# A change to a kernel

A Trainium2 kernel in raw Bass. Each change is traced through the code before it is run; then its result is given, and at the end why.

## The kernel

This version passes the check below. Parts that the changes do not touch are left out, as marked.

~~~python
import math
from contextlib import ExitStack
import concourse.bass as bass
from concourse import mybir
F32 = mybir.dt.float32
BF16 = mybir.dt.bfloat16
F16 = mybir.dt.float16
I32 = mybir.dt.int32
ALU = mybir.AluOpType
ACT = mybir.ActivationFunctionType
AX_X = mybir.AxisListType.X
RMAX = bass.bass_isa.ReduceOp.max
P = 128
TPG = 4
GPC = 4
TPC = TPG * GPC
SPC = 2
TPS = TPC // SPC
SW = 76
TWIN = 11
UT = 11
UPP = 8
DVE_TILES = (5,)
CPP = 5
UW = 104
D3 = 96
RANGES = 3
HR = 33
HB = 14
KR = 5
OHS = P + 2
LR = 15
GB = 14
SLACK = 40
WIDE = 512
D = 32
MUL = 8
HID = 64
WN = 4 * MUL * MUL
DM = 8 * MUL
ALPHA = 0.25
C110 = 1.0 / 3.0 ** 0.5
SI_SCALE = 1.0 / MUL ** 0.5
EPS = 1e-5
def gnn_program(nc, x_d, src_d, dst_d, first_d, efT_d, sh_d, w1_d, b1_d, w2_d, si_d, out_d):
    n_out = out_d.shape[0]
    NPAD = x_d.shape[0]
    NP = NPAD // P
    CHUNKS = src_d.shape[0]
    TILES = CHUNKS * TPC
    GROUPS = CHUNKS * GPC
    WIDES = -(-(n_out + SW) // WIDE)
    SUMW = WIDES * WIDE
    NC = P
    SKIPS = -(-NP * D // WIDE)
    PAIRS = CHUNKS // 2
    PT = CPP * TPC + UPP * UT
    PATTERNS = -(-TILES // PT)
    U = PATTERNS * UPP
    DT = U * UT
    CG = (TILES - DT) // TPC
    LAST = TILES - UPP * UT
    REGULAR = (PATTERNS - 1) * PT
    RW = HR * TWIN
    LW = -(-RANGES * RW // 4) * 4
    RISE = n_out / CHUNKS
    NG = NP // GB
    HBS = NP // HB
    SPLITS = 2
    SC = NP // SPLITS
    SHARES = UT - 1
    HPC = GPC // 2
# ... lines 73 to 75 left out
    def dve_evicts(i):
        return len(DVE_TILES) * (i // UT) + sum(t < i % UT for t in DVE_TILES)
    def act_evicts(i):
        return i - dve_evicts(i)
    def chunk_tile(n):
        return n // CPP * PT + n % CPP * TPC
    def unit_tile(u):
        return (u // UPP * PT + CPP * TPC if u < U - UPP else LAST) + u % UPP * UT
    SRC_LOADS = sum(1 + (unit_tile(n * UPP) % TPC != 0) + ((unit_tile(n * UPP) + UPP * UT) % TPC != 0)
                    for n in range(PATTERNS))
    def chunk_turn(n):
        return U * (n + 1) // CG
    def chunks_of(u):
        return [n for n in range(CG) if chunk_turn(n) == u]
    def last_chunk_of(g):
        return CHUNKS - 1 if g == NG - 1 else min(CHUNKS - 1, math.ceil((GB * P * (g + 1) + SLACK) / RISE) - 1)
    def turn_of(g):
        tiles = TPC * (last_chunk_of(g) + 1)
        unit = max(u for u in range(U) if unit_tile(u) < tiles)
        chunk = max(n for n in range(CG) if chunk_tile(n) < tiles)
        return max(unit + 2, chunk_turn(chunk) + 1)
    groups_at = {turn_of(g): g for g in range(NG)}
    assert len(groups_at) == NG
    def tile_of(slot):
        return slot // 2 + slot % 2 * TPS
    def slot_of(tile):
        return tile % TPS * 2 + tile // TPS
    def counted_tiles(row):
        return (row[:, 0:REGULAR].rearrange("p (n q) -> p n q", q=PT)[:, :, CPP * TPC:PT], row[:, LAST:TILES])
    def counted_places(t):
        return t[:, 0:DT - UPP * UT].rearrange("p (n q) -> p n q", q=UPP * UT), t[:, DT - UPP * UT:DT]
    ctx = ExitStack()
    with ctx:
        def sb(name, shape, dt=F32):
            return ctx.enter_context(nc.sbuf_tensor(name, shape, dt))
        def sem(name):
            return ctx.enter_context(nc.semaphore(name))
        y_d = nc.dram_tensor("scaled_x_table", (NPAD, D), F32).ap()
        x1_d = nc.dram_tensor("x1_table", (NPAD, D), F32).ap()
        x_sb = sb("x_sb", [P, NP, D])
        CW = HR * RANGES * P // 2
        room = [sb(f"room{k}", [P, CW]) for k in range(2)]
        z_sb, q_sb = (t[:, 0:NC * D].rearrange("p (c f) -> p c f", f=D) for t in room)
# ... lines 119 to 121 left out
        root = sb("root", [P, NP])
        dinv = sb("dinv", [P, NP])
        mean = sb("mean", [P, NP])
        var = sb("var", [P, NP])
        std = sb("std", [P, NP])
        x1T = [t[:, NC * D + TILES:NC * D + TILES + WIDE] for t in room]
        z_row = sb("z_row", [P, GB, D])
        z_sq = sb("z_sq", [P, GB, D])
# ... lines 130 to 148 left out
        lane_f = sb("lane_f", [P, WIDE])
# ... lines 150 to 166 left out
        sh = [sb(f"sh{k}", [P, TPC, 4]) for k in range(2)]
# ... lines 168 to 173 left out
        def staged(at, shape):
            size = 1
            for d in shape:
                size *= d
            names = "abc"[:len(shape)]
            return stage[:, at:at + size].rearrange(f"p ({' '.join(names)}) -> p {' '.join(names)}",
                                                    **dict(zip(names, shape)))
# ... lines 181 to 188 left out
        near_lanes = sb("near_lanes", [P, LW], F16)
# ... lines 190 to 213 left out
        blocks = q_sb[:, 0:NP, :]
# ... lines 215 to 222 left out
        ps = ctx.enter_context(nc.psum_tensor("ps", [P, 8, 512], F32))
        ps_w = [ps[:, 2 * b:2 * b + 2, :].rearrange("p a (t n) -> p (a t) n", t=2) for b in range(2)]
        ps_h2 = ps[:, 4, :]
        ps_bank = [[ps[:, 2 * b + m, :] for m in range(2)] for b in range(2)]
        ps_pair = ps[:, 6, 0:SPC * SW].rearrange("p (s w) -> p s w", s=SPC)
        ps_xt, ps_si = ps[:, 4, :], ps[:, 0, :]
        ps_mlane = [ps[:, 5 + 2 * b, 0:SW] for b in range(2)]
        ps_sh = [ps[:, 5 + 2 * b, 128:128 + 4 * TPC].rearrange("p (t m) -> p t m", m=4) for b in range(2)]
        ps_sum = [ps[0:m, 7 - l, 0:SPC * SW].rearrange("p (s w) -> p s w", s=SPC) for l, m in enumerate((D, DM))]
        ps_rows = [ps[:, 7 - l, 0:GB * D] for l in range(2)]
        ps_wide = [ps[0:m, 7 - l, :] for l, m in enumerate((D, DM))]
        ps_ring = [ps[:, RANGES * b:RANGES * (b + 1), 0:RW] for b in range(2)]
        ps_dense = ps[:, 6, 0:D3]
        ps_unit = ps[0:D3, 7, 0:UW]
        ps_pos = ps[:, 7, P:P + U]
        ps_low = ps[:, 7, 0:P]
# ... lines 239 to 278 left out
        s_mlane = sem("s_mlane")
        s_shp = sem("s_shp")
# ... lines 281 to 289 left out
        s_dacc = sem("s_dacc")
# ... lines 291 to 297 left out
        s_edge = [sem(f"s_edge{k}") for k in range(2)]
# ... lines 299 to 301 left out
        s_acc = [sem(f"s_acc{l}") for l in range(2)]
# ... lines 303 to 306 left out
        s_tr = [sem(f"s_tr{l}") for l in range(2)]
        s_ld = [sem(f"s_ld{l}") for l in range(2)]
        s_node = [sem(f"s_node{l}") for l in range(2)]
        s_last = [sem(f"s_last{l}") for l in range(2)]
        s_var = [sem(f"s_var{l}") for l in range(2)]
# ... lines 312 to 323 left out
        s_ft = sem("s_ft")
        s_prod = sem("s_prod")
        s_red = sem("s_red")
        s_msg = sem("s_msg")
        s_out = sem("s_out")
        def blocks_of(t, g):
            return t[:, g * GB:(g + 1) * GB, :]
        x_flat = x_sb[:].rearrange("p h f -> p (h f)")
        def skip_pieces(q):
            return [(c, min(P, NP * D - c)) for c in range(q * WIDE, min(NP * D, (q + 1) * WIDE), P)]
        block = ctx.enter_context(nc.Block())
        rows_at = {last_chunk_of(g) + 3: g for g in range(NG - 1)}
# ... lines 336 to 390 left out
            def load_edges(n):
                k = n % 2
                if n >= 2:
                    sp.wait_ge(s_msg, 2 * (n - 1))
                sp.dma_start(efT[k][:], efT_d[n]).then_inc(s_edge[k], 16)
                sp.dma_start(sh[k][:], sh_d[n]).then_inc(s_edge[k], 16)
# ... lines 397 to 442 left out
            def place(made, cols, base, pattern):
                pool.wait_ge(s_pool_c, made)
                pool.affine_select(out=places[:, cols], in_=places[:, cols], compare_op=ALU.not_equal, fill=1.0, base=base,
                                   pattern=pattern, channel_multiplier=1).then_inc(s_pool_c, 1)
# ... lines 447 to 493 left out
        def _(act):
            def clear_sums(layer):
                act.activation(sumT[layer], zero_b[0:sumT[layer].shape[0], 0:1].to_broadcast([sumT[layer].shape[0], SUMW]),
                               ACT.Copy).then_inc(s_zero, 1)
# ... lines 498 to 514 left out
            def middle_part():
                act.wait_ge(s_rest, 1)
                act.activation(table[:, :, D:2 * D], blocks, ACT.Copy).then_inc(s_mid_part, 1)
            def evict(u, t):
                i = u * UT + t
                act.wait_ge(s_count, i + 1)
                if t == 0 and u == 1:
                    act.wait_ge(s_low_part, 1)
                elif t == 0 and u >= 2:
                    act.wait_ge(s_evict, act_evicts(UT * (u - 1)))
                    act.wait_ge(s_apply, u - 1)
                act.activation(counts[u % 2][:, :, t * TWIN:(t + 1) * TWIN].rearrange("p (r h) w -> p r h w", r=RANGES),
                               ps_ring[i % 2].rearrange("p r (h w) -> p r h w", w=TWIN),
                               ACT.Copy).then_inc(s_evict, 1)
            def take_rows(u):
                act.wait_ge(s_apply, u + 1)
                if u >= 1:
                    act.wait_ge(s_placed, u)
                    act.wait_ge(s_dsb, u)
                act.activation(rows_u[:], ps_dense, ACT.Copy).then_inc(s_dsb, 1)
            def deviations(layer, g):
                cut = slice(g * GB, (g + 1) * GB)
                act.wait_ge(s_var[layer], g + 1)
                act.activation(std[:, cut], var[:, cut], ACT.Sqrt, bias=eps[:], scale=1.0 / D).then_inc(s_std[layer], 1)
            def all_deviations(layer):
                act.wait_ge(s_last[layer], 1)
                act.wait_ge(s_std[layer], NG - 1)
                act.activation(std[:], var[:], ACT.Sqrt, bias=eps[:], scale=1.0 / D).then_inc(s_std[layer], 1)
# ... lines 543 to 553 left out
            all_deviations(0)
            act.wait_ge(s_tr[0], NG)
            clear_sums(1)
            for q in range(SKIPS):
                parts_of = skip_pieces(q)
                act.wait_ge(s_xt, q + 1)
                act.activation(x1T[q % 2][0:parts_of[-1][1], 0:P * len(parts_of)], ps_xt[0:parts_of[-1][1], 0:P * len(parts_of)],
                               ACT.Copy).then_inc(s_xtc, 1)
                act.wait_ge(s_si, q + 1)
                if q == 0:
                    act.wait_ge(s_table[1], 16 * NG)
                a, b = parts_of[0][0], sum(parts_of[-1])
                act.activation(x_flat[:, a:b], ps_si[:, 0:b - a], ACT.Copy).then_inc(s_sic, 1)
            def rectify(q):
                act.wait_ge(s_h, q + 1)
                if q >= 2:
                    act.wait_ge(s_w, 2 * (q - 1))
                act.activation(hT[q % 2][:], ps_h2, ACT.Relu, bias=b1[:]).then_inc(s_relu, 1)
            def scalars(n):
                k = n % 2
                act.wait_ge(s_g[1][k], 16 * TPC * (n // 2 + 1))
                if n >= 2:
                    act.wait_ge(s_prod, 2 * GPC * (n - 1))
                act.activation(feat[k][:, :, 0::2, :], xg[k][:, :, 0:MUL].unsqueeze(2).to_broadcast([P, TPC, 2, MUL]),
                               ACT.Copy).then_inc(s_scal, 1)
                act.activation(vec[k][:].rearrange("p t m i -> p t i m"),
                               xg[k][:, :, MUL:D].rearrange("p t (i m) -> p t i m", m=3), ACT.Copy).then_inc(s_scal, 1)
            def harmonics(n):
                k = n % 2
                act.wait_ge(s_edge[k], 32 * (n // 2) + 32)
                if n >= 2:
                    act.wait_ge(s_msg, 2 * (n - 1))
                act.activation(ps_sh[k].rearrange("p (t q) m -> p t q m", q=SPC),
                               sh[k][:].rearrange("p (q t) m -> p t q m", q=SPC), ACT.Copy).then_inc(s_shp, 1)
            act.wait_ge(s_win, 128)
            act.wait_ge(s_w2x, 11)
            act.wait_ge(s_b2, 9)
            act.wait_ge(s_mlane, 2)
            harmonics(0)
            late = {n + 1: g for n, g in rows_at.items()}
            for n in range(CHUNKS):
                rectify(HPC * n)
                scalars(n)
                if n + 1 < CHUNKS:
                    harmonics(n + 1)
                rectify(HPC * n + 1)
                if n in late:
                    deviations(1, late[n])
            all_deviations(1)
        @block.tensor
        def _(pe):
# ... lines 605 to 609 left out
            for n in range(CHUNKS):
# ... lines 611 to 615 left out
                if n % 4 == 3:
                    mm.then_inc(s_tmm, 1)
            pe.wait_ge(s_near, 1)
            all_near = pe.value_load(near[0:1, 0:1], min_val=0, max_val=1)
# ... lines 620 to 639 left out
            def wait_sums_bank():
                if chunks_in[0]:
                    pe.wait_ge(s_acc[0], SPC * chunks_in[0])
                if units_in[0]:
                    pe.wait_ge(s_dacc, units_in[0])
                if groups_out[0]:
                    pe.wait_ge(s_ld[0], groups_out[0])
            def window_sums(n):
                k = n % 2
                pe.wait_ge(s_g[0][k], 16 * TPC * (n // 2 + 1))
                pe.wait_ge(s_oh[0], n + 1)
                wait_sums_bank()
                chunks_in[0] += 1
                for t in range(TPC):
                    mm = pe.matmul(ps_sum[0][:, t // TPS, :], xg[k][:, t, :], oh[0][k][:, t, :],
                                   start=(t % TPS == 0), stop=(t % TPS == TPS - 1))
                mm.then_inc(s_sum[0], 1)
            def message_sums(n, tiles=range(TPS)):
                k = n % 2
                if tiles[0] == 0:
                    pe.wait_ge(s_msg, 2 * n + 2)
                    pe.wait_ge(s_oh[1], n + 1)
                    if n >= 1:
                        pe.wait_ge(s_acc[1], SPC * n)
                for t in tiles:
                    mm = pe.matmul(ps_pair, msg[k][:, SPC * t:SPC * (t + 1), :].rearrange("p s f -> p (s f)"), oh[1][k][:, t::TPS, :],
                                   start=(t == 0), stop=(t == TPS - 1))
                if tiles[-1] == TPS - 1:
                    mm.then_inc(s_sum[1], 1)
            def wide_sums(layer, rows, n, landed):
                HALVES = TPC // 2
                with pe.Fori(0, WIDES) as v:
                    if layer == 0:
                        pe.wait_ge(*landed)
                    else:
                        pe.wait_ge(s_msg, 2 * n + 2)
                    for m in range(HALVES):
                        pe.wait_ge(s_woh[layer], n * (WIDES * HALVES) + v * HALVES + m + 1)
                        for t in range(2):
                            row = 2 * m + t if layer == 0 else slot_of(2 * m + t)
                            mm = pe.matmul(ps_wide[layer], rows[:, row, :], wide_oh[layer][:, t, :],
                                           start=(m == 0 and t == 0), stop=(m == HALVES - 1 and t == 1))
                        mm.then_inc(s_wmm[layer], 1)
                pe.wait_ge(s_wmm[layer], (n + 1) * (WIDES * HALVES) + 1)
                pe.sem_inc(s_sum[layer], 1)
            def sums_to_rows(layer, g, gathered, dense):
                pe.wait_ge(s_acc[layer], SPC * gathered)
                if layer == 0:
                    pe.wait_ge(s_dacc, dense)
                    groups_out[0] += 1
                if g >= 1:
                    pe.wait_ge(s_ld[layer], g)
                for b in range(GB):
                    col = (g * GB + b) * P
                    mm = pe.matmul(ps_rows[layer][:, b * D:(b + 1) * D], sumT[layer][:, col:col + P],
                                   parts[0:D3, :] if layer == 0 else places[:], start=True, stop=True)
                mm.then_inc(s_tr[layer], 1)
            def count_tile(i):
                pe.wait_ge(s_spread, i + 1)
                if i >= 2:
                    if (i - 2) % UT in DVE_TILES:
                        pe.wait_ge(s_evict_d, dve_evicts(i - 1))
                    else:
                        pe.wait_ge(s_evict, act_evicts(i - 1))
                for r in range(RANGES):
                    mm = pe.matmul(ps_ring[i % 2][:, r, :], ohlow[:, i % LR, 0:P], spread[i % KR][:, r * RW:(r + 1) * RW],
                                   start=True, stop=True)
                mm.then_inc(s_count, 1)
            def apply_counts(u, share):
                if share == 0:
# ... lines 710 to 719 left out
                if share == SHARES - 1:
                    mm.then_inc(s_apply, 1)
            def place_unit(u):
                pe.wait_ge(s_dsb, u + 1)
                pe.wait_ge(s_place, u + 1)
                wait_sums_bank()
                units_in[0] += 1
                pe.matmul(ps_unit, rows_u[:], place_u[:], start=True, stop=True).then_inc(s_placed, 1)
# ... lines 728 to 740 left out
            def pick_rows(tile):
                pe.wait_ge(s_ohs, tile * 2 + 3)
                pe.matmul(ps_low, ohlow[:, 0, 0:P], ident_b[:], start=True, stop=True).then_inc(s_turned, 1)
                pe.wait_ge(s_turnedc, tile + 1)
                for j in range(HBS):
                    if j >= 4:
                        pe.wait_ge(s_pick, tile * (2 * HBS) + 2 * (j - 4) + 1)
                    for v in range(3):
                        mm = pe.matmul(ps_piece[j], ohlowT, table[:, j * HB:(j + 1) * HB, v * D:(v + 1) * D],
                                       start=(v == 0), stop=(v == 2))
                    mm.then_inc(s_piece, 1)
# ... lines 752 to 784 left out
            for q in range(SKIPS):
# ... lines 786 to 793 left out
                for b, (c, w) in enumerate(skip_pieces(q)):
                    mm = pe.matmul(ps_si[:, b * P:b * P + w], x1T[q % 2][0:w, b * P:(b + 1) * P], si[0:w, 0:w],
                                   start=True, stop=True)
                mm.then_inc(s_si, 1)
            pe.wait_ge(s_sic, SKIPS)
            def hidden_pair(n, k, m, edges, first):
                if m == 0:
                    pe.wait_ge(s_edge[k], edges)
                if not first:
                    pe.wait_ge(s_relu, HPC * n + m)
                pe.matmul(ps_h2, w1[:, 2 * m:2 * m + 2, :].rearrange("p g h -> p (g h)"), efT[k][:],
                          start=True, stop=True).then_inc(s_h, 1)
            def weights(n, j, first=False):
                if not first:
                    pe.wait_ge(s_prod, 2 * (GPC * n + j - 1))
                for v in range(2):
                    pe.matmul(ps_bank[j % 2][v], ones_b[:],
                              b2p[:].rearrange("p h f -> p (h f)"), start=True, stop=False)
                pe.wait_ge(s_relu, HPC * n + j // 2 + 1)
                for v in range(2):
                    t = j % 2 * 2 + v
                    mm = pe.matmul(ps_bank[j % 2][v], hT[j // 2][:, t * P:(t + 1) * P],
                                   w2t[:].rearrange("p h c o i -> p (h c o i)"), start=False, stop=True)
                mm.then_inc(s_w, 1)
            def message_rows(n):
                return msg[n % 2]
            def chunk(n, k, edges, at, sums, done=None, pieces=1):
                hidden_pair(n, k, 0, edges, at == 0)
                weights(n, 0, at == 0)
                weights(n, 1, at == 0)
                hidden_pair(n, k, 1, edges, False)
                if done is not None:
                    sums_to_rows(1, done, n - 1, 0)
                elif at and pieces == 2:
                    sums(n - 1, range(0, TPS // 2))
                weights(n, 2)
                weights(n, 3)
                if done is not None:
                    pe.wait_ge(s_ld[1], done + 1)
                    sums(n - 1)
                elif at and pieces == 2:
                    sums(n - 1, range(TPS // 2, TPS))
                elif at:
                    sums(n - 1)
            with pe.If(all_near == 1):
                for n in range(CHUNKS):
                    chunk(n, n % 2, 32 * (n // 2) + 32, n,
                          message_sums, rows_at.get(n), 2)
                message_sums(CHUNKS - 1)
                sums_to_rows(1, NG - 1, CHUNKS, 0)
            with pe.Else():
                for k in range(2):
                    chunk(k, k, 32, k, lambda m: wide_sums(1, message_rows(m), m, None))
                with pe.Fori(1, PAIRS) as i:
# ... lines 848 to 853 left out
        def _(dve):
            steps = [0]
            def step(ins):
                steps[0] += 1
                ins.then_inc(s_dve_c, 1)
                dve.wait_ge(s_dve_c, steps[0])
# ... lines 860 to 862 left out
            dve.tensor_tensor(rel_b[:].rearrange("p (m t) -> p m t", t=TPS), dst_i[:].rearrange("p (m t) -> p m t", t=TPS),
                              first_of.to_broadcast([P, CHUNKS * SPC, TPS]), ALU.subtract).then_inc(s_rel, 1)
            dve.wait_ge(s_pool_c, 1)
            step(dve.tensor_copy(lane_f[:], lane_i[:]))
            step(dve.tensor_copy(lane[:], lane_f[:, 0:NC].unsqueeze(2).to_broadcast([P, NC, TPC])))
            dve.wait_ge(s_rel, 2)
            def tile_one_hots(i):
                if i >= 4:
                    dve.wait_ge(s_tmm, i - 3)
                dve.tensor_tensor(oht[:, i % 4],
                                  rel_tile[:, 4 * TPC * i:4 * TPC * (i + 1)].rearrange("p (n t) -> p n t", t=TPC).unsqueeze(
                                      2).to_broadcast([P, 4, TWIN, TPC]),
                                  lane[:, 0:TWIN, :].unsqueeze(1).to_broadcast([P, 4, TWIN, TPC]),
                                  ALU.is_equal).then_inc(s_toh, 1)
# ... lines 877 to 917 left out
            def halves(t, k):
                return t[:, 2048 * k:2048 * (k + 1)].rearrange("p (c t) -> p c t", t=TPC)
            def degree_one_hots(i, k, n):
                cols = slice(n * TPC, n * TPC + TPC) if isinstance(n, int) else bass.ds(n * TPC, TPC)
                for v, m, oht in ((hi, NP, ohhi), (lo, NC, ohlo)):
                    dve.tensor_tensor(halves(oht, k)[:, 0:m, :], v[:, cols].unsqueeze(1).to_broadcast([P, m, TPC]),
                                      lane[:, 0:m, :], ALU.is_equal).then_inc(s_doh, 1)
# ... lines 925 to 1024 left out
            def tiles(t, first, count):
                if isinstance(first, int):
                    return t[:, first:first + count]
                return t[:, bass.ds(first, count)]
            def one_hots(layer, n):
                k = n % 2
                if n >= 2:
                    dve.wait_ge(s_sum[layer], n - 1)
                a = chunk_tile(n) if layer == 0 else n * TPC
                spans_of = near_lanes[:, 0:SW] if layer == 0 else ps_mlane[k]
                if layer == 1:
                    dve.wait_ge(s_shp, n + 1)
                dve.tensor_tensor(oh[layer][k], rel_b[:, a:a + TPC].unsqueeze(2).to_broadcast([P, TPC, SW]),
                                  spans_of.unsqueeze(1).to_broadcast([P, TPC, SW]),
                                  ALU.is_equal).then_inc(s_oh[layer], 1)
            def load_bases(tile):
                at = tile // TPG
                _, found = nc.values_load_multi_w_load_instructions(
                    first_i[0:1, at:at + GPC], engines=[mybir.EngineType.DVE], min_val=0, max_val=n_out,
                    skip_runtime_bounds_check_because="the first edges of spans point to nodes 0 to n_out, the padding's")
                return found[::GPC // SPC]
            def add_sums(n, bases):
                dve.wait_ge(s_sum[1], n + 1)
                if n:
                    dve.wait_ge(s_acc[1], SPC * n)
                for v in range(SPC):
                    at = bass.ds(bases[v], SW)
                    part = slice(v * DM, (v + 1) * DM)
                    dve.tensor_tensor(sumT_all[part, at], sumT_all[part, at], ps_pair[part, v, :],
                                      ALU.add).then_inc(s_acc[1], 1)
            def add_wide_sums(layer, n, reduced=None, of=None):
                HALVES = TPC // 2
                dsts, first = (dst_f, n * TPC) if of is None else of
                chain = (1 + 2 * WIDES) * n
                if layer == 1:
                    dve.wait_ge(s_red, reduced)
                dve.wait_ge(s_wadd[layer], chain)
                dve.tensor_copy(wide_lane, lane_f[:]).then_inc(s_wadd[layer], 1)
                with dve.Fori(0, WIDES) as v:
                    dve.wait_ge(s_wadd[layer], chain + 2 * v + 1)
                    for m in range(HALVES):
                        made = n * (WIDES * HALVES) + v * HALVES + m
                        dve.wait_ge(s_wmm[layer], made + 1)
                        dve.tensor_tensor(wide_oh[layer], tiles(dsts, first + 2 * m, 2).unsqueeze(2).to_broadcast([P, 2, WIDE]),
                                          wide_lane.unsqueeze(1).to_broadcast([P, 2, WIDE]),
                                          ALU.is_equal).then_inc(s_woh[layer], 1)
                    dve.wait_ge(s_woh[layer], made + 1)
                    dve.tensor_scalar(wide_lane, wide_lane, float(WIDE), None,
                                      ALU.add).then_inc(s_wadd[layer], 1)
                    dve.wait_ge(s_wmm[layer], made + 2)
                    at = bass.ds(v * WIDE, WIDE)
                    dve.tensor_tensor(sumT_all[0:(D, DM)[layer], at], sumT_all[0:(D, DM)[layer], at], ps_wide[layer], ALU.add).then_inc(s_wadd[layer], 1)
                dve.wait_ge(s_wadd[layer], chain + 2 * WIDES + 1)
                dve.sem_inc(s_acc[layer], SPC)
            def link(layer, ins):
                links[layer] += 1
                ins.then_inc(s_node[layer], 1)
                return links[layer]
            links = [0, 0]
            def spread_over(t, g):
                return t[:, g * GB:(g + 1) * GB].unsqueeze(2).to_broadcast([P, GB, D])
            def fetch_rows(layer, g, z):
                dve.wait_ge(s_tr[layer], g + 1)
                rows = ps_rows[layer].rearrange("p (h f) -> p h f", f=D)
                if layer == 0:
                    dve.tensor_tensor(z, rows, spread_over(dinv, g), ALU.mult).then_inc(s_ld[0], 1)
                    dve.wait_ge(s_ld[0], g + 1)
                    dve.wait_ge(s_node[0], link(0, dve.tensor_tensor(z, z, blocks_of(x_sb, g), ALU.add)))
                else:
                    dve.wait_ge(s_sic, SKIPS)
                    dve.tensor_tensor(z, rows, blocks_of(x_sb, g), ALU.add).then_inc(s_ld[1], 1)
            def centre(layer, g, z):
                cols = slice(g * GB, (g + 1) * GB)
                if layer == 1:
                    dve.wait_ge(s_ld[1], g + 1)
                dve.wait_ge(s_node[layer], link(layer, dve.tensor_reduce(mean[:, cols], z, AX_X, ALU.add)))
                dve.wait_ge(s_node[layer], link(layer, dve.scalar_tensor_tensor(
                    out=z, in0=spread_over(mean, g), scalar=-1.0 / D, in1=z, op0=ALU.mult, op1=ALU.add)))
                dve.wait_ge(s_node[layer], link(layer, dve.tensor_tensor(z_sq[:], z, z, ALU.mult)))
                return dve.tensor_reduce(var[:, cols], z_sq[:], AX_X, ALU.add)
            def scale(layer, g, z, made):
                cols = slice(g * GB, (g + 1) * GB)
                dve.wait_ge(s_std[layer], made)
                dve.wait_ge(s_node[layer], link(layer, dve.reciprocal(root[:, cols], std[:, cols])))
                to = x_sb if layer == 0 else q_sb
                dve.tensor_tensor(blocks_of(to, g), z, spread_over(root, g), ALU.mult).then_inc(s_row[layer], 1)
            def normalise(layer, buffer):
                links[layer] = 0
                dve.wait_ge(s_std[layer], NG - 1)
                for g in range(NG):
                    fetch_rows(layer, g, blocks_of(buffer, g))
                    last = centre(layer, g, blocks_of(buffer, g))
                    dve.wait_ge(s_node[layer], link(layer, last))
                dve.sem_inc(s_last[layer], 1)
                for g in range(NG):
                    scale(layer, g, blocks_of(buffer, g), NG)
            def rest_of_high_part():
                dve.wait_ge(s_high_part, 1)
                dve.wait_ge(s_table[0], 16 * SPLITS)
                dve.tensor_tensor(blocks, blocks, table[:, :, 0:D], ALU.subtract).then_inc(s_rest, 1)
            def low_part():
                dve.wait_ge(s_mid_part, 1)
                dve.tensor_tensor(table[:, :, 2 * D:D3], blocks, table[:, :, D:2 * D],
                                  ALU.subtract).then_inc(s_low_part, 1)
            def spread_tile(i):
                if i >= KR:
                    dve.wait_ge(s_count, i - KR + 1)
                dve.tensor_scalar(ohlow[:, i % LR, 0:P + 1], low_lanes[:, :, 0:43], low[:, i:i + 1], None,
                                  ALU.is_equal).then_inc(s_ohlow, 1)
                dve.tensor_scalar(spread[i % KR], near_lanes[:], key[:, i:i + 1], None, ALU.is_equal).then_inc(s_spread, 1)
            def evict(u, t):
                i = u * UT + t
                dve.wait_ge(s_count, i + 1)
                if u >= 2:
                    dve.wait_ge(s_apply, u - 1)
                dve.tensor_copy(counts[u % 2][:, :, t * TWIN:(t + 1) * TWIN].rearrange("p (r h) w -> p r h w", r=RANGES),
                                ps_ring[i % 2].rearrange("p r (h w) -> p r h w", w=TWIN)).then_inc(s_evict_d, 1)
            gathered_adds, dense_adds, bases = [0], [0], []
            def wait_adds():
                if gathered_adds[0]:
                    dve.wait_ge(s_acc[0], gathered_adds[0])
                if dense_adds[0]:
                    dve.wait_ge(s_dacc, dense_adds[0])
            def load_unit_bases(u):
                _, bases = nc.values_load_multi_w_load_instructions(
                    unit_first[0:1, u:u + 4], engines=[mybir.EngineType.DVE], min_val=0, max_val=n_out,
                    skip_runtime_bounds_check_because="the first edges of tiles point to nodes 0 to n_out, the padding's")
                return bases
            def place_of(u):
                if u >= 1:
                    dve.wait_ge(s_placed, u)
                dve.tensor_scalar(place_u[:], lane_f[:, 0:UW], pos[:, u:u + 1], None, ALU.is_equal).then_inc(s_place, 1)
            def add_unit(u):
                if u % 4 == 0:
                    bases[:] = load_unit_bases(u)
                dve.wait_ge(s_placed, u + 1)
                wait_adds()
                at = bass.ds(bases[u % 4], UW)
                dve.tensor_tensor(sumT_all[0:D3, at], sumT_all[0:D3, at], ps_unit, ALU.add).then_inc(s_dacc, 1)
                dense_adds[0] += 1
            def add_gathered(n, bases):
                dve.wait_ge(s_sum[0], n + 1)
                for v in range(SPC):
                    wait_adds()
                    at = bass.ds(bases[v], SW)
                    dve.tensor_tensor(sumT_all[0:D, at], sumT_all[0:D, at], ps_sum[0][:, v, :],
                                      ALU.add).then_inc(s_acc[0], 1)
                    gathered_adds[0] += 1
            def clear_pads(k):
                dve.memset(counts[k][:, :, UT * TWIN:P], 0.0).then_inc(s_pads, 1)
# ... lines 1175 to 1259 left out
                    with dve.Fori(0, TPC) as t:
                        add_picked_rows(m, t)
                    add_wide_sums(0, m + CG, of=(dst_c, m * TPC))
                dve.sem_inc(s_dacc, U)
                normalise(0, z_sb)
            dve.wait_ge(s_zero, 2)
            for b in range(2):
                dve.tensor_copy(ps_mlane[b], lane_f[:, 0:SW]).then_inc(s_mlane, 1)
            dve.wait_ge(s_mlane, 2)
            def features(n, k, landed, first):
                dve.wait_ge(s_g[1][k], landed)
                dve.wait_ge(s_shp, n + 1)
                if not first:
                    dve.wait_ge(s_prod, 2 * GPC * n)
                    dve.wait_ge(s_ft, 2 * n)
                dve.tensor_tensor(dots[:], xg[k][:, :, MUL:D].rearrange("p t (i m) -> p t i m", m=3),
                                  ps_sh[k][:, :, 1:4].unsqueeze(2).to_broadcast([P, TPC, MUL, 3]),
                                  ALU.mult).then_inc(s_ft, 1)
                dve.wait_ge(s_ft, 2 * n + 1)
                dve.tensor_reduce(feat[k][:, :, 1, :], dots[:], AX_X, ALU.add).then_inc(s_ft, 1)
            def products(n, k, j, first):
                g = GPC * n + j
# ... lines 1282 to 1286 left out
                dve.tensor_tensor(
# ... lines 1288 to 1290 left out
                    .to_broadcast([P, TPG, 3, MUL, MUL]),
                    ALU.mult).then_inc(s_prod, 1)
                dve.tensor_tensor(
                    prod[b][:, :, 3:6],
                    ps_w[b][:, :, 3 * MUL * MUL:].rearrange("p t (o i) -> p t o i", o=MUL).unsqueeze(2)
                    .to_broadcast([P, TPG, 3, MUL, MUL]),
                    vec[k][:, cut].unsqueeze(3).to_broadcast([P, TPG, 3, MUL, MUL]),
                    ALU.mult).then_inc(s_prod, 1)
            def reduce_products(n, k, j):
                g = GPC * n + j
                dve.wait_ge(s_prod, 2 * g + 2)
                dve.tensor_reduce(
                    msg[k][:, TPG * j:TPG * (j + 1), 2 * MUL:DM],
                    prod[j % 2].rearrange("p t c o i -> p t (c o) i"),
                    AX_X, ALU.add).then_inc(s_red, 1)
            def messages(n, k):
                dve.wait_ge(s_red, GPC * n + GPC)
                dve.tensor_tensor(msg[k][:, :, 4 * MUL:DM], msg[k][:, :, 4 * MUL:DM],
                                  ps_sh[k][:, :, 0:1].to_broadcast([P, TPC, 4 * MUL]), ALU.mult).then_inc(s_msg, 1)
                dve.tensor_tensor(msg[k][:, :, 0:3 * MUL].rearrange("p t (m o) -> p t m o", m=3),
                                  msg[k][:, :, 2 * MUL:3 * MUL].unsqueeze(2).to_broadcast([P, TPC, 3, MUL]),
                                  ps_sh[k][:, :, 1:4].unsqueeze(3).to_broadcast([P, TPC, 3, MUL]),
                                  ALU.mult).then_inc(s_msg, 1)
            def edge_chunk(n, k, landed, at, near_sums, done=None):
                first = at == 0
                features(n, k, landed, first)
                dve.wait_ge(s_ft, 2 * n + 2)
                dve.wait_ge(s_scal, 2 * n + 2)
                if at >= 2:
                    dve.wait_ge(s_sum[1], n - 1)
                if near_sums and at >= 1:
                    bases = load_bases(TPC * (n - 1))
                for j in range(GPC):
                    products(n, k, j, first and j < 2)
                    if near_sums and j == 0:
                        one_hots(1, n)
                    if j >= 1:
                        reduce_products(n, k, j - 1)
                    if not near_sums and j == 1 and at >= 1:
                        add_wide_sums(1, n - 1, GPC * n + 1)
                    if done is not None and j == 2:
                        fetch_rows(1, done, blocks_of(z_sb, done))
                    if near_sums and j == 3 and at >= 1 and done is None:
                        add_sums(n - 1, bases)
                reduce_products(n, k, GPC - 1)
                messages(n, k)
                if done is not None:
                    add_sums(n - 1, bases)
            with dve.If(all_near == 1):
                for n in range(CHUNKS):
                    edge_chunk(n, n % 2, 16 * TPC * (n // 2 + 1), n, True, rows_at.get(n))
                    if n in rows_at:
                        centre(1, rows_at[n], blocks_of(z_sb, rows_at[n])).then_inc(s_var[1], 1)
                    if n - 2 in rows_at:
                        scale(1, rows_at[n - 2], blocks_of(z_sb, rows_at[n - 2]), rows_at[n - 2] + 1)
                add_sums(CHUNKS - 1, load_bases(TPC * (CHUNKS - 1)))
                fetch_rows(1, NG - 1, blocks_of(z_sb, NG - 1))
                centre(1, NG - 1, blocks_of(z_sb, NG - 1)).then_inc(s_last[1], 1)
                scale(1, NG - 1, blocks_of(z_sb, NG - 1), NG)
            with dve.Else():
                dve.sem_inc(s_var[1], NG - 1)
                for k in range(2):
                    edge_chunk(k, k, 16 * TPC, k, False)
                with dve.Fori(1, PAIRS) as i:
                    for k in range(2):
                        edge_chunk(2 * i + k, k, 16 * TPC * i + 16 * TPC, 2, False)
                add_wide_sums(1, CHUNKS - 1, GPC * CHUNKS)
                normalise(1, z_sb)
def kernel(**inputs):
    import numpy as np
    import concourse.bacc as bacc
    from concourse.bass_utils import run_bass_kernel_spmd
    x, src, dst = (np.asarray(inputs[n]) for n in ("x", "src", "dst"))
    ef, sh = np.asarray(inputs["edge_attr_32"]), np.asarray(inputs["edge_attr_4"])
    w1, b1 = np.asarray(inputs["L1_gnn_W1"]), np.asarray(inputs["L1_gnn_b1"])
    w2, b2 = np.asarray(inputs["L1_gnn_W2"]), np.asarray(inputs["L1_gnn_b2"])
    si0, si1 = np.asarray(inputs["L1_gnn_si_w0"]), np.asarray(inputs["L1_gnn_si_w1"])
    n, e = x.shape[0], src.shape[0]
    chunks = -(-e // (P * TPC))
    chunks += chunks % 2
    ep = chunks * P * TPC
    rows = -(-(n + 1) // P) * P
    def padded(a, count, value=0):
        out = np.full((count, *a.shape[1:]), value, a.dtype)
        out[:a.shape[0]] = a
        return out
    dst_p = padded(dst, ep, n)
    w1_g = np.zeros((P, GPC, HID), w1.dtype)
    for g in range(GPC):
        w1_g[D * g:D * (g + 1), g, :] = w1
    w2_p = np.zeros((P, WN), w2.dtype)
    for to, of in enumerate((0, 1, 3, 2)):
        w2_p[0:HID, 64 * to:64 * to + 64] = w2[:, 64 * of:64 * of + 64]
        w2_p[HID, 64 * to:64 * to + 64] = b2[64 * of:64 * of + 64]
    si_p = np.zeros((P, P), si0.dtype)
    for g in range(P // D):
        si_p[D * g:D * g + MUL, D * g:D * g + MUL] = si0
        for m in range(3):
            si_p[D * g + MUL + m:D * (g + 1):3, D * g + MUL + m:D * (g + 1):3] = si1
    arrays = {
        "x": padded(x, rows),
        "src": np.ascontiguousarray(padded(src, ep).reshape(chunks, TPC, P).transpose(0, 2, 1)),
        "dst": np.ascontiguousarray(dst_p.reshape(chunks * TPC, P).T),
        "first": np.ascontiguousarray(dst_p[::TPG * P].reshape(1, -1)),
        "efT": np.ascontiguousarray(padded(ef, ep).reshape(chunks, GPC, TPG * P, D).transpose(0, 1, 3, 2)
                                    .reshape(chunks, GPC * D, TPG * P)),
        "sh": np.ascontiguousarray(padded(sh, ep).reshape(chunks, TPC, P, 4).transpose(0, 2, 1, 3)),
        "w1": w1_g,
        "b1": np.ascontiguousarray(b1.reshape(-1, 1)),
        "w2": w2_p,
        "si": si_p,
    }
    nc = bacc.Bacc("TRN2", target_bir_lowering=False, num_devices=1)
    args = [nc.dram_tensor(f"in_{name}", a.shape, mybir.dt.from_np(a.dtype), kind="ExternalInput").ap()
            for name, a in arrays.items()]
    out = nc.dram_tensor("out_rows", (n, D), F32, kind="ExternalOutput").ap()
    gnn_program(nc, *args, out)
    r = run_bass_kernel_spmd(nc, [{f"in_{name}": a for name, a in arrays.items()}], core_ids=[0])
    return r.results[0]["out_rows"]
~~~

## The check

Each version is built for the chip and then run in the instruction-level simulator with its race detector on. The run must end, and the outputs must be finite and agree with the reference within bounds. A version can fail by a data race, a semaphore race, a deadlock, NaN or inf, wrong values, a read of memory that it has not written, or a refusal by the build. The simulator fills memory that was never written with NaN and refuses most reads of bytes that still belong to an earlier tile.

## Change 1, to the kernel above

~~~diff
--- before.py
+++ after.py
@@ -226,10 +226,10 @@
         ps_bank = [[ps[:, 2 * b + m, :] for m in range(2)] for b in range(2)]
         ps_pair = ps[:, 6, 0:SPC * SW].rearrange("p (s w) -> p s w", s=SPC)
         ps_xt, ps_si = ps[:, 4, :], ps[:, 0, :]
-        ps_mlane = [ps[:, 5 + 2 * b, 0:SW] for b in range(2)]
-        ps_sh = [ps[:, 5 + 2 * b, 128:128 + 4 * TPC].rearrange("p (t m) -> p t m", m=4) for b in range(2)]
+        ps_mlane = ps[:, 5, 0:SW]
+        ps_sh = [ps[:, 5, 128 + 4 * TPC * b:128 + 4 * TPC * (b + 1)].rearrange("p (t m) -> p t m", m=4) for b in range(2)]
         ps_sum = [ps[0:m, 7 - l, 0:SPC * SW].rearrange("p (s w) -> p s w", s=SPC) for l, m in enumerate((D, DM))]
-        ps_rows = [ps[:, 7 - l, 0:GB * D] for l in range(2)]
+        ps_rows = [ps[:, 7, 0:GB * D]] * 2
         ps_wide = [ps[0:m, 7 - l, :] for l, m in enumerate((D, DM))]
         ps_ring = [ps[:, RANGES * b:RANGES * (b + 1), 0:RW] for b in range(2)]
         ps_dense = ps[:, 6, 0:D3]
@@ -588,9 +588,9 @@
             act.wait_ge(s_win, 128)
             act.wait_ge(s_w2x, 11)
             act.wait_ge(s_b2, 9)
-            act.wait_ge(s_mlane, 2)
+            act.wait_ge(s_mlane, 1)
             harmonics(0)
-            late = {n + 1: g for n, g in rows_at.items()}
+            late = {n + 3: g for n, g in rows_at.items()}
             for n in range(CHUNKS):
                 rectify(HPC * n)
                 scalars(n)
@@ -682,18 +682,20 @@
                         mm.then_inc(s_wmm[layer], 1)
                 pe.wait_ge(s_wmm[layer], (n + 1) * (WIDES * HALVES) + 1)
                 pe.sem_inc(s_sum[layer], 1)
-            def sums_to_rows(layer, g, gathered, dense):
-                pe.wait_ge(s_acc[layer], SPC * gathered)
-                if layer == 0:
-                    pe.wait_ge(s_dacc, dense)
-                    groups_out[0] += 1
-                if g >= 1:
-                    pe.wait_ge(s_ld[layer], g)
-                for b in range(GB):
+            def sums_to_rows(layer, g, gathered, dense, blocks=range(GB)):
+                if blocks[0] == 0:
+                    pe.wait_ge(s_acc[layer], SPC * gathered)
+                    if layer == 0:
+                        pe.wait_ge(s_dacc, dense)
+                        groups_out[0] += 1
+                    if g >= 1:
+                        pe.wait_ge(s_ld[layer], g)
+                for b in blocks:
                     col = (g * GB + b) * P
                     mm = pe.matmul(ps_rows[layer][:, b * D:(b + 1) * D], sumT[layer][:, col:col + P],
                                    parts[0:D3, :] if layer == 0 else places[:], start=True, stop=True)
-                mm.then_inc(s_tr[layer], 1)
+                if blocks[-1] == GB - 1:
+                    mm.then_inc(s_tr[layer], 1)
             def count_tile(i):
                 pe.wait_ge(s_spread, i + 1)
                 if i >= 2:
@@ -817,28 +819,27 @@
                 mm.then_inc(s_w, 1)
             def message_rows(n):
                 return msg[n % 2]
-            def chunk(n, k, edges, at, sums, done=None, pieces=1):
+            def chunk(n, k, edges, at, sums, pieces=1):
                 hidden_pair(n, k, 0, edges, at == 0)
                 weights(n, 0, at == 0)
                 weights(n, 1, at == 0)
                 hidden_pair(n, k, 1, edges, False)
-                if done is not None:
-                    sums_to_rows(1, done, n - 1, 0)
-                elif at and pieces == 2:
+                if at and pieces == 2:
                     sums(n - 1, range(0, TPS // 2))
                 weights(n, 2)
                 weights(n, 3)
-                if done is not None:
-                    pe.wait_ge(s_ld[1], done + 1)
-                    sums(n - 1)
-                elif at and pieces == 2:
+                if at and pieces == 2:
                     sums(n - 1, range(TPS // 2, TPS))
                 elif at:
                     sums(n - 1)
             with pe.If(all_near == 1):
                 for n in range(CHUNKS):
                     chunk(n, n % 2, 32 * (n // 2) + 32, n,
-                          message_sums, rows_at.get(n), 2)
+                          message_sums, 2)
+                    if n in rows_at:
+                        sums_to_rows(1, rows_at[n], n - 1, 0, range(0, GB // 2))
+                    if n - 1 in rows_at:
+                        sums_to_rows(1, rows_at[n - 1], n - 2, 0, range(GB // 2, GB))
                 message_sums(CHUNKS - 1)
                 sums_to_rows(1, NG - 1, CHUNKS, 0)
             with pe.Else():
@@ -1031,7 +1032,7 @@
                 if n >= 2:
                     dve.wait_ge(s_sum[layer], n - 1)
                 a = chunk_tile(n) if layer == 0 else n * TPC
-                spans_of = near_lanes[:, 0:SW] if layer == 0 else ps_mlane[k]
+                spans_of = near_lanes[:, 0:SW] if layer == 0 else ps_mlane
                 if layer == 1:
                     dve.wait_ge(s_shp, n + 1)
                 dve.tensor_tensor(oh[layer][k], rel_b[:, a:a + TPC].unsqueeze(2).to_broadcast([P, TPC, SW]),
@@ -1093,21 +1094,36 @@
                 else:
                     dve.wait_ge(s_sic, SKIPS)
                     dve.tensor_tensor(z, rows, blocks_of(x_sb, g), ALU.add).then_inc(s_ld[1], 1)
-            def centre(layer, g, z):
-                cols = slice(g * GB, (g + 1) * GB)
+            def mean_of(layer, g, z):
                 if layer == 1:
                     dve.wait_ge(s_ld[1], g + 1)
-                dve.wait_ge(s_node[layer], link(layer, dve.tensor_reduce(mean[:, cols], z, AX_X, ALU.add)))
-                dve.wait_ge(s_node[layer], link(layer, dve.scalar_tensor_tensor(
-                    out=z, in0=spread_over(mean, g), scalar=-1.0 / D, in1=z, op0=ALU.mult, op1=ALU.add)))
-                dve.wait_ge(s_node[layer], link(layer, dve.tensor_tensor(z_sq[:], z, z, ALU.mult)))
-                return dve.tensor_reduce(var[:, cols], z_sq[:], AX_X, ALU.add)
-            def scale(layer, g, z, made):
+                link(layer, dve.tensor_reduce(mean[:, g * GB:(g + 1) * GB], z, AX_X, ALU.add))
+            def less_mean(layer, g, z):
+                dve.wait_ge(s_node[layer], links[layer])
+                link(layer, dve.scalar_tensor_tensor(
+                    out=z, in0=spread_over(mean, g), scalar=-1.0 / D, in1=z, op0=ALU.mult, op1=ALU.add))
+            def squares(layer, z):
+                dve.wait_ge(s_node[layer], links[layer])
+                link(layer, dve.tensor_tensor(z_sq[:], z, z, ALU.mult))
+            def variance(layer, g):
+                dve.wait_ge(s_node[layer], links[layer])
+                return dve.tensor_reduce(var[:, g * GB:(g + 1) * GB], z_sq[:], AX_X, ALU.add)
+            def centre(layer, g, z):
+                mean_of(layer, g, z)
+                less_mean(layer, g, z)
+                squares(layer, z)
+                return variance(layer, g)
+            def inverse(layer, g, made):
                 cols = slice(g * GB, (g + 1) * GB)
                 dve.wait_ge(s_std[layer], made)
-                dve.wait_ge(s_node[layer], link(layer, dve.reciprocal(root[:, cols], std[:, cols])))
+                link(layer, dve.reciprocal(root[:, cols], std[:, cols]))
+            def scaled(layer, g, z):
+                dve.wait_ge(s_node[layer], links[layer])
                 to = x_sb if layer == 0 else q_sb
                 dve.tensor_tensor(blocks_of(to, g), z, spread_over(root, g), ALU.mult).then_inc(s_row[layer], 1)
+            def scale(layer, g, z, made):
+                inverse(layer, g, made)
+                scaled(layer, g, z)
             def normalise(layer, buffer):
                 links[layer] = 0
                 dve.wait_ge(s_std[layer], NG - 1)
@@ -1263,9 +1279,8 @@
                 dve.sem_inc(s_dacc, U)
                 normalise(0, z_sb)
             dve.wait_ge(s_zero, 2)
-            for b in range(2):
-                dve.tensor_copy(ps_mlane[b], lane_f[:, 0:SW]).then_inc(s_mlane, 1)
-            dve.wait_ge(s_mlane, 2)
+            dve.tensor_copy(ps_mlane, lane_f[:, 0:SW]).then_inc(s_mlane, 1)
+            dve.wait_ge(s_mlane, 1)
             def features(n, k, landed, first):
                 dve.wait_ge(s_g[1][k], landed)
                 dve.wait_ge(s_shp, n + 1)
@@ -1311,7 +1326,7 @@
                                   msg[k][:, :, 2 * MUL:3 * MUL].unsqueeze(2).to_broadcast([P, TPC, 3, MUL]),
                                   ps_sh[k][:, :, 1:4].unsqueeze(3).to_broadcast([P, TPC, 3, MUL]),
                                   ALU.mult).then_inc(s_msg, 1)
-            def edge_chunk(n, k, landed, at, near_sums, done=None):
+            def edge_chunk(n, k, landed, at, near_sums, centred=None, ready=None):
                 first = at == 0
                 features(n, k, landed, first)
                 dve.wait_ge(s_ft, 2 * n + 2)
@@ -1328,21 +1343,29 @@
                         reduce_products(n, k, j - 1)
                     if not near_sums and j == 1 and at >= 1:
                         add_wide_sums(1, n - 1, GPC * n + 1)
-                    if done is not None and j == 2:
-                        fetch_rows(1, done, blocks_of(z_sb, done))
-                    if near_sums and j == 3 and at >= 1 and done is None:
+                    if centred is not None:
+                        z = blocks_of(z_sb, centred)
+                        if j == 1:
+                            fetch_rows(1, centred, z)
+                        if j == 2:
+                            mean_of(1, centred, z)
+                        if j == 3:
+                            less_mean(1, centred, z)
+                    if ready is not None and j == 1:
+                        inverse(1, ready, ready + 1)
+                    if ready is not None and j == 2:
+                        scaled(1, ready, blocks_of(z_sb, ready))
+                    if near_sums and j == 3 and at >= 1:
                         add_sums(n - 1, bases)
                 reduce_products(n, k, GPC - 1)
+                if centred is not None:
+                    squares(1, z)
                 messages(n, k)
-                if done is not None:
-                    add_sums(n - 1, bases)
+                if centred is not None:
+                    variance(1, centred).then_inc(s_var[1], 1)
             with dve.If(all_near == 1):
                 for n in range(CHUNKS):
-                    edge_chunk(n, n % 2, 16 * TPC * (n // 2 + 1), n, True, rows_at.get(n))
-                    if n in rows_at:
-                        centre(1, rows_at[n], blocks_of(z_sb, rows_at[n])).then_inc(s_var[1], 1)
-                    if n - 2 in rows_at:
-                        scale(1, rows_at[n - 2], blocks_of(z_sb, rows_at[n - 2]), rows_at[n - 2] + 1)
+                    edge_chunk(n, n % 2, 16 * TPC * (n // 2 + 1), n, True, rows_at.get(n - 2), rows_at.get(n - 4))
                 add_sums(CHUNKS - 1, load_bases(TPC * (CHUNKS - 1)))
                 fetch_rows(1, NG - 1, blocks_of(z_sb, NG - 1))
                 centre(1, NG - 1, blocks_of(z_sb, NG - 1)).then_inc(s_last[1], 1)
~~~

### Trace

1. The diff, hunk by hunk.
 - PSUM views: `ps_mlane` becomes one view, bank 5 columns 0–75. `ps_sh[0]` and `ps_sh[1]` are now both in bank 5, columns 128–191 and 192–255. `ps_rows` for both layers is bank 7.
 - ACT: `s_mlane` target 2 becomes 1; `late` moves from n+1 to n+3.
 - `sums_to_rows` takes a block range, with waits on the first part and `s_tr` on the last.
 - PE `chunk` loses `done`; the two halves of `sums_to_rows` follow chunks n and n+1.
 - `one_hots` reads the single `ps_mlane`.
 - `centre` and `scale` are split into pieces on `s_node`.
 - DVE writes `ps_mlane` once.
 - `edge_chunk` takes `centred` (n-2 in `rows_at`) and `ready` (n-4), and `add_sums` is no longer delayed.

2. Extents. `ps_mlane` ends at 76 and `ps_sh` starts at 128, with 64 columns per copy, ending at 256 of 512. No bytes overlap. DVE and ACT may both access PSUM and all these values are F32, so the operands are legal.

3. `s_mlane`. One `tensor_copy(ps_mlane, ...)` increments it to 1; DVE and ACT both wait for 1. The first write therefore precedes `harmonics(0)` and `one_hots(1, 0)`. The printed counts agree.

4. Bank 7. Do `ps_rows[1]` matmuls meet another user? In the near loop `ps_pair` is bank 6, the weights use banks 0–3, `ps_h2` is bank 4, and `ps_sh` has left bank 7. The only reader of bank 7 is `fetch_rows(1, ...)`, which waits `s_tr[1] >= g+1`; the next group's first half waits `s_ld[1] >= g`. This bank is ordered.

5. Bank 5. Does ACT's write of one `ps_sh` copy overlap DVE's reads of the other copy or of `ps_mlane`? `harmonics(n+1)` waits `s_edge` and, from its index 2 on, `act.wait_ge(s_msg, 2 * (n - 1))` with its own index, which is 2n for chunk n+1. That means `messages(n-1)` is complete. It says nothing about chunk n.

6. First trip, n=0. ACT does `harmonics(0)`, giving `s_shp=1`, then `rectify(0)`, `scalars(0)` and `harmonics(1)`. The last has no `s_msg` wait because its index is below 2; it needs only `s_edge[1] >= 32`. DVE in `edge_chunk(0)` passes `s_shp >= 1` and reads `ps_sh[0]` in `features`. It later reads `ps_mlane` in `one_hots(1, 0)` and `ps_sh[0]` again in `messages(0, 0)`. `scalars(0)` waits only for the gathered rows, and `rectify(0)` only for `s_h >= 1`. No line makes `harmonics(1)` wait for any of those DVE reads, nor makes the reads in `features` and `one_hots(1, 0)` wait for `s_shp >= 2`.

7. Middle trip, n=10. `harmonics(11)` waits `s_msg >= 20`, the end of `messages(9)`. DVE, past that same point, starts `features(10)`, which waits only `s_shp >= 11`, already given by `harmonics(10)`. ACT then writes bank 5 columns 192–255 while DVE reads columns 128–191, or 0–75 in `one_hots(1, 10)`. Does an earlier wait on ACT serialise them? `scalars(10)` waits `s_prod >= 8*9 = 72`, all from chunks 0–8; `rectify(20)` waits `s_h >= 21` and `s_w >= 38`. None concerns DVE's chunk 10. The last trip with a successor, n = CHUNKS-2, has the same form.

8. The bytes differ, so is this still a conflict? The Trainium skill's PSUM page says that any two engines of TensorE, ScalarE and VectorE on the same bank and 32-partition quadrant at once collide, even at disjoint columns, and the hardware does not arbitrate. Both accesses span 128 partitions, hence all four quadrants. Before the change, chunk parity chose bank 5 or 7, and `ps_mlane` was duplicated along with it: with k=0 read in bank 5, `harmonics(n+1)` wrote bank 7. That separation is gone and no wait replaces it. This is an unordered PSUM bank conflict.

9. `sumT` reads against adds. Formerly, on a `done` chunk, `add_sums(n-1)` came after `fetch_rows`, which waits `s_tr`. That ordering is removed. Now PE reads group g's columns with only `s_acc[1] >= 2*(n-1)`, while DVE may run `add_sums(n-1)` at j=3. With n = `last_chunk_of(g) + 3`, that add is for chunk last+2, whose sorted destinations should lie past the group's end. The addresses come from registers, so actual bytes are disjoint if `last_chunk_of` holds, which the sums' completeness also requires. The values stay right; a detector working on whole ranges would object, but that is not needed for the finding.

10. Can the new order stall? The second half follows chunk n+1 on PE. DVE fetches in `edge_chunk(n+2)` at j=1, and PE reaches `s_tr` needing only DVE's chunk n+1 products and `s_acc` for chunk n. `deviations` comes after all ACT work of chunk n+3 and waits on `s_var` from the end of DVE's chunk n+2. `inverse` runs in chunk n+4. No cycle appears.

11. Do the late stages fit before the last chunk? Sizes are not given. SW=76 for 1024 edges suggests a rise near 130 nodes per chunk, so 1792 nodes is about 14 chunks; with a last group nearly that long, n+4 = last+7 would fit. This is an inference.

12. `s_node` chains. `mean_of` links, `less_mean` waits `links[1]`, `squares` likewise, and `variance` waits before reading `z_sq`. `inverse` then `scaled` do the same, and `z` is set in the loop before `squares` uses it. Each dependent read has its wait.

13. Weighing. The counts, chains and bank 7 use hold up. The first fault met is bank 5: `harmonics(1)` already has nothing ordering it against DVE's chunk 0 reads in `features` and `one_hots`, and it recurs every chunk. The residual doubt is whether the detector takes ACT–DVE conflicts at disjoint columns. The forecast is a race reported as a PSUM bank conflict.

Verdict before the run: it fails with a data race (chance of passing: 24 in 100).

### Result

The version failed with a data race.

~~~text
PsumBankConflict: PSUM bank conflict (core 0): Activation WRITE(ps) and the earlier DVE READ(ps) both use PSUM bank 5, partitions 0-31, and nothing orders them: the earlier instruction is DVE instruction #2333 and engine Activation is only synchronized with DVE instructions through #2332.
Prior Instruction I-31867 : DVE TensorTensor wait:S[s_shp]>=1 out=[dt.float32@stage_set+1536:[[4704, 128], [1, 384]]] in=[dt.float32@xg0_set+8:[[512, 128], [32, 16], [1, 24]], dt.float32@ps_set+2689:[[4096, 128], [4, 16], [0, 8], [1, 3]]] op=AluOpType.mult  update:S[s_ft]++1
Current Instruction I-3500 : ACT Activation wait:S[s_edge1]>=32 out=[dt.float32@ps_set+2752:[[4096, 128], [1, 64]]] in=[dt.float32@sh1_set:[[64, 128], [4, 8], [32, 2], [1, 4]], 0, 1, 0] func=ActivationFunctionType.Copy  update:S[s_shp]++1
~~~

## Trying a fix

Steps 5, 6 and 8 of the trace already found this fault. The message's ACT write at `ps_set+2752` is `harmonics(1)`, waiting only for `s_edge1>=32`. DVE #2333 reads `ps_set+2689` in `features(0)`, while Activation is synchronized only through #2332. Both offsets lie in bank 5.

~~~diff
--- before.py
+++ after.py
@@ -582,6 +582,6 @@
                 k = n % 2
                 act.wait_ge(s_edge[k], 32 * (n // 2) + 32)
-                if n >= 2:
-                    act.wait_ge(s_msg, 2 * (n - 1))
+                if n >= 1:
+                    act.wait_ge(s_msg, 2 * n)
                 act.activation(ps_sh[k].rearrange("p (t q) m -> p t q m", q=SPC),
                                sh[k][:].rearrange("p (q t) m -> p t q m", q=SPC), ACT.Copy).then_inc(s_shp, 1)
@@ -595,9 +595,9 @@
                 rectify(HPC * n)
                 scalars(n)
-                if n + 1 < CHUNKS:
-                    harmonics(n + 1)
                 rectify(HPC * n + 1)
                 if n in late:
                     deviations(1, late[n])
+                if n + 1 < CHUNKS:
+                    harmonics(n + 1)
             all_deviations(1)
         @block.tensor
~~~

`harmonics(n)` now follows both instructions of `messages(n-1)`, and `features(n)` still waits for `s_shp`, so bank 5 alternates between the engines. Moving the call behind `rectify(HPC * n + 1)` avoids a deadlock, since the chunk's last weights need that result before its messages can finish. Bank 7 stays with the rows. Remaining risks are a hidden race between group reads and `add_sums` on `sumT`, and late stages whose chunk counts are not printed. Chance of passing: 85 in 100.

The patched version passed the check.

The pass confirms the bank 5 cure: each ACT copy after the first now waits for the previous chunk's `messages`, and `features` still waits for `s_shp`. The patched version was not run on a chip. It gives up the overlap of `harmonics(n + 1)` with DVE's chunk n, so the two `ps_sh` copies no longer serve as a double buffer. The wait and the move were tested only together.

## Why change 1 failed

The rule is in the Trainium skill's PSUM page: ScalarE and VectorE on one bank × quadrant at once collide even at disjoint columns, and the hardware does not arbitrate. Before the change, `5 + 2 * b` gave each parity its own bank. By that page an actual overlap on a chip raises `PSUM_COLLISION` and can give DVE's read wrong data, while a write that met only a read landed intact (not run).

The trace in hindsight. The forecast before the first run was right. Steps 6 and 8 decided it.

Step 10 is false in "`s_acc` for chunk n": `message_sums(n)` waits `s_acc[1] >= SPC * n`, which covers adds of chunks 0 to n-1. Its conclusion of no cycle survives.

Step 7's "waits only `s_shp >= 11`" leaves out the waits of `features` on `s_g[1]`, `s_prod` and `s_ft`; none of these waits depends on `harmonics(11)`, so its conclusion stands.

Step 13's doubt over disjoint columns is settled by the result: the checker counts them.

Step 9's "a detector working on whole ranges would object" was a guess. The patched version leaves the printed waits between `add_sums` and `sums_to_rows` unchanged, and it passed. Step 11 rested on an inferred rise per chunk; the patched version keeps the same stages, and its run ended.

To carry over. When a change packs double-buffered PSUM views into one bank, recheck each engine's accesses of one copy, reads included, against another engine's accesses of the other copy: parity waits protect bytes, while the bank × quadrant needs its own ordering.
